# A change to a kernel

A Trainium2 kernel in raw Bass. Each change is traced through the code before it is run; then its result is given, and at the end why.

## The inputs

From the reference program:

~~~python
kernel_name = 'mk_xattn_ffn_d2_seqx_r8_e7f5ba'
~~~

The reference program's inputs, by name, type and shape:

~~~text
x: float32 [16, 128, 256]
ctx_2048: float32 [16, 128, 256]
mask_Bx1x2048_fk1: float32 [16, 1, 256]
L0_xattn_ssm_kernel: float32 [16, 256]
L0_xattn_D: float32 [16]
L0_ffn_gate_w: float32 [1024, 256]
L0_ffn_gate_b: float32 [1024]
L0_ffn_val_w: float32 [1024, 256]
L0_ffn_val_b: float32 [1024]
L0_ffn_out_w: float32 [256, 1024]
L0_ffn_out_b: float32 [256]
L1_xattn_Wq: float32 [128, 128]
L1_xattn_bq: float32 [128]
L1_xattn_Wk: float32 [128, 128]
L1_xattn_bk: float32 [128]
L1_xattn_Wv: float32 [128, 128]
L1_xattn_bv: float32 [128]
L1_ffn_Wc: float32 [512, 256]
L1_ffn_temperature: float32 []
L1_ffn_genes: float32 [512, 32]
L1_ffn_Wd: float32 [256, 32]
L1_ffn_Wu: float32 [256, 32]
L1_ffn_norm_w: float32 [256]
L1_ffn_scale: float32 []
~~~

## The kernel

This version passes the check below. Parts that the changes do not touch are left out, as marked.

~~~python
from contextlib import ExitStack
import concourse.bass as bass
from concourse import mybir
F32 = mybir.dt.float32
BF16 = mybir.dt.bfloat16
U32 = mybir.dt.uint32
ALU = mybir.AluOpType
ACT = mybir.ActivationFunctionType
AX = mybir.AxisListType
P = 128
MAGIC = 12582912.0
LN_EPS = 1e-5
RMS_EPS = 1.1920928955078125e-07
NEG = 1000000.0
GONE = -1.0e30
TOPK = 32
PER = 8
GAMMA_AT = 7
def split3(eng, whole, rest, parts):
    eng.tensor_copy(parts[0], whole)
    eng.drain()
    eng.tensor_tensor(rest, whole, parts[0], ALU.subtract)
    eng.drain()
    eng.tensor_copy(parts[1], rest)
    eng.drain()
    return eng.tensor_tensor(parts[2], rest, parts[1], ALU.subtract)
def build(nc, a, out):
    B, C, L = a["x"].shape
    H, HD = a["ssm"].shape[0], C // a["ssm"].shape[0]
    HID = a["gate_w"].shape[0]
# ... lines 31 to 36 stand in the diff
    SEQUENCES = [("x", 0), ("x", 1), ("ctx", 0), ("ctx", 1)] + [(kind, n) for n in range(2, B // 2) for kind in ("x", "ctx")]
    TERM_Q, TERM_K = (0, 0, 0, 1, 1, 2), (0, 1, 2, 0, 1, 0)
    NT = len(TERM_Q)
    GRP, HALF = H // 2, P // 2
    ROWS = HD * NT
    ROW_MASK, ROW_MAX = ROWS, ROWS + NT
    K_MAX, K_ALL = ROWS + NT, ROWS + NT + 3
    assert C == P and L == 2 * P and HD == 8 and K_ALL <= HALF and KG * GD == P
    scr_toep = nc.dram_tensor("scr_toep", [H, P + L], F32, kind="Internal").ap()
    scr_q = nc.dram_tensor("scr_q", [2, P, NT, L], BF16, kind="Internal").ap()
    scr_k = nc.dram_tensor("scr_k", [2, P, NT, L], BF16, kind="Internal").ap()
    scr_mask = nc.dram_tensor("scr_mask", [B, 2, NT, L], BF16, kind="Internal").ap()
    scr_o = nc.dram_tensor("scr_o", [2, H, HD + 1, L], F32, kind="Internal").ap()
    scr_r = nc.dram_tensor("scr_r", [2, H, L], F32, kind="Internal").ap()
    with ExitStack() as ctx:
        def sb(name, shape, dt=F32):
            return ctx.enter_context(nc.sbuf_tensor(name, shape, dt))
        def sem(name):
            return ctx.enter_context(nc.semaphore(name))
        pairs = [ctx.enter_context(nc.psum_tensor(f"pair{i}", [P, 1024], F32)) for i in range(2)]
        banks = [pair[:, 512 * i:512 * (i + 1)] for pair in pairs for i in range(2)]
        banks += [ctx.enter_context(nc.psum_tensor(f"bank{i}", [P, 512], F32)) for i in range(4, 8)]
        ident = sb("ident", [P, P])
        ident16 = sb("ident16", [P, P], BF16)
        half_neg = sb("half_neg", [P, 16])
        wgvT = sb("wgvT", [P, KL, 2 * HID], BF16)
        woT = sb("woT", [P, KH, L], BF16)
        wqkvT = sb("wqkvT", [P, 3, P])
        wcT = sb("wcT", [P, KL, G])
        wduT = sb("wduT", [P, 2 * L])
        genes = sb("genes", [P, KG, GD])
        b6 = sb("b6", [P, 2 * HID], BF16)
        gammas = sb("gammas", [P, 3])
        inv_gammas = sb("inv_gammas", [P, 3])
        out_b = sb("out_b", [P, L])
        bv0 = sb("bv0", [P, C])
        bqk = sb("bqk", [P, 2])
        temp_scale = sb("temp_scale", [P, 2])
# ... lines 75 to 85 left out
        mask_rows = sb("mask_rows", [B, L])
        aug = sb("aug", [B, 2, L])
        aug_rest = sb("aug_rest", [B, 2, L])
        aug_parts = sb("aug_parts", [B, 2, 3, L], BF16)
        abs_sum = sb("abs_sum", [P, 3])
        one_rows = sb("one_rows", [3, GRP, L], BF16)
        stat6_all = sb("stat6_all", [P, B, 6])
        mv_all = sb("mv_all", [P, B, 2])
        rstd_all = sb("rstd_all", [P, B])
        shift_all = sb("shift_all", [P, B])
# ... lines 96 to 102 left out
        ctx_all = sb("ctx_all", [P, B, L])
# ... lines 104 to 132 left out
        mask32_all = sb("mask32_all", [P, B, 32])
# ... lines 134 to 158 left out
        x3 = ring(3, "qT", [P, L])
        xr = ring(3, "qT", [P, L])
        xrT = inside("qT", [P, KL, P])
        down = inside("qT", [P, L])
        logits = ring(2, "toep", [P, G])
        left = inside("toep", [P, G])
        e_all = inside("toep", [P, G])
        e_left = inside("toep", [P, G])
        w_top = inside("toep", [P, G])
        wT = inside("toep", [P, KG, P])
        dx = inside("toep", [P, L])
        dxu = inside("toep", [P, L])
        res = [sb(f"res{k}", [P, L]) for k in range(2)]
        best = sb("best", [P, TOPK])
        best_e = sb("best_e", [P, TOPK])
        exprT = sb("exprT", [P, P])
        made = {}
        def s(name):
            if name not in made:
                made[name] = ctx.enter_context(nc.semaphore(name))
            return made[name]
        (MEAN1, VAR1, RSTD1, NM1, MEAN2, VAR2, RSTD2, NM2, MEAN3, VAR3, RSTD3, NM3, QX, SX, SG, KAPPA, QH, RH, SH, SO,
         NB, WS, RS, R0) = range(24)
        def col(b, n, m=1):
            return st[:, b % 2, n:n + m]
        bank16 = [b[:].bitcast(BF16) for b in banks]
        M, SC, O, X5, X6, X7 = pairs[0], pairs[1], banks[4], banks[5], banks[6], banks[7]
        tops = [slice(HALF * j, HALF * j + K_MAX) for j in range(2)]
        stacks = [slice(HALF * j, HALF * j + K_ALL) for j in range(2)]
        turn5, turn6, turn7, turn_o = {}, {}, {}, {}
        def live(b):
            return 0 <= b < B
        block = ctx.enter_context(nc.Block())
        @block.tensor
        def _(pe):
            pe.wait_ge(s("ident_ready"), 1)
            pe.sem_inc(s("ident_ready"), -1)
            def sequence(n):
# ... lines 197 to 200 left out
                else:
                    pe.wait_ge(s("mirrored"), at + 1)
                    batches = [res[b][:] for b in range(2)]
# ... lines 204 to 281 left out
            def take6(*user):
                if turn6:
                    pe.wait_ge(s("x6_free"), len(turn6))
                else:
                    pe.wait_ge(s("seq_T0_taken"), B // 2)
                turn6[user] = len(turn6) + 1
            def take7(*user):
                if turn7:
                    pe.wait_ge(s("x7_free"), len(turn7))
                else:
                    pe.wait_ge(s("seq_T1_taken"), B // 2)
                turn7[user] = len(turn7) + 1
# ... lines 294 to 297 left out
            def transpose_y(b):
# ... lines 299 to 302 left out
                for sh in range(KL):
                    mm = pe.transpose(X7[:, sh * P:(sh + 1) * P], yT[:, b // QB, sh, b % QB, :], ident[:])
# ... lines 305 to 363 left out
            def project_v(b):
# ... lines 365 to 371 left out
                for sh in range(KL):
                    cols = slice(sh * P, (sh + 1) * P)
                    pe.matmul(X7[:, cols], ctx_m[b % NC][:, cols], wqkvT[:, 2, :], start=True, stop=False)
                    mm = pe.matmul(X7[:, cols], mask_b[b % NC][:, cols], bv0[:], start=False, stop=True)
# ... lines 376 to 406 left out
            def values(b, q):
                if not live(b):
                    return
                if q == 0:
                    pe.wait_ge(s("x7_free"), turn7["v", b])
# ... lines 412 to 424 left out
                    at = th * P
                    mm = pe.transpose(bank16[4][0:6 * GRP, at:at + P],
                                      nm_parts[:, th].rearrange("p j n g -> p (j n g)"), ident16[:])
                mm.then_inc(s("nm_T_ready"), 1)
            def transpose_xr(b):
                if not live(b):
                    return
                pe.wait_ge(s("xr_ready"), b + 1)
                take7("xr", b)
                for n in range(KL):
                    mm = pe.transpose(X7[:, n * P:(n + 1) * P], xr[b % 3][:, n * P:(n + 1) * P], ident[:])
                mm.then_inc(s("xrT_filled"), 1)
            def logits_product(b):
                if not live(b):
                    return
                take7("logits", b)
                for k in range(KL):
                    mm = pe.matmul(X7[:], xrT[:, k, :], wcT[:, k, :], start=(k == 0), stop=(k == KL - 1))
                mm.then_inc(s("logits_filled"), 1)
            def transpose_weights(b):
                if not live(b):
                    return
                pe.wait_ge(s("w_ready"), b + 1)
                take7("weights", b)
                for k in range(KG):
                    mm = pe.transpose(X7[:, k * P:(k + 1) * P], w_top[:, k * P:(k + 1) * P], ident[:])
                mm.then_inc(s("wT_filled"), 1)
            def expressed(b):
                if not live(b):
                    return
                take7("expressed", b)
                for k in range(KG):
                    mm = pe.matmul(X7[GD * k:GD * (k + 1), 0:P], genes[:, k, :], wT[:, k, :], start=True, stop=True)
                mm.then_inc(s("expr_filled"), 1)
            def down_up(b):
# ... lines 460 to 466 stand in the diff
                gate(m - 2, 0)
                logits_product(m - 10)
                maxima(m - 7, 1)
                value(m - 2, 0)
                later_convolve(m - 2, 0)
                transpose_y(m)
                later_convolve(m - 2, 1)
                gate(m - 2, 1)
                scores(m - 8, 0)
                later_convolve(m - 2, 2)
                out_weights(m - 1)
                value(m - 2, 1)
                maxima(m - 7, 2)
                transpose_weights(m - 11)
                scores(m - 8, 1)
                later_convolve(m - 2, 3)
                project_qk(m - 5)
                projection_weights(m - 1)
                maxima(m - 7, 3)
                scores(m - 8, 2)
                transpose_xq(m - 1)
                later_convolve(m - 2, 4)
                values(m - 8, 0)
                scores(m - 8, 3)
                maxima(m - 7, 4)
                expressed(m - 11)
                scores(m - 8, 4)
                values(m - 8, 1)
                later_convolve(m - 2, 5)
                maxima(m - 7, 5)
                scores(m - 8, 5)
                down_up(m - 11)
                ffn_product(m - 3)
                scores(m - 8, 6)
                maxima(m - 7, 6)
# ... lines 502 to 511 left out
            for m in range(18, B + 11):
# ... lines 513 to 537 left out
                down_up(m - 11)
# ... lines 539 to 549 left out
        def _(sp):
# ... lines 551 to 592 left out
            for n, src in enumerate((a["temperature"], a["scale"])):
                sp.dma_start(temp_scale[:, n:n + 1], bass.AP(src.tensor, 0, [[0, P], [1, 1]])).then_inc(s("small_in"), 16)
# ... lines 595 to 607 left out
            for run in (3, 2, 1):
                terms = slice(first, first + run)
                sp.dma_start(scr_mask[:, 0, terms, :], aug_parts[:, 0, TERM_Q[first]:TERM_Q[first] + 1, :].broadcast_to([B, run, L])
# ... lines 611 to 628 left out
            def load_x(b):
                if not live(b):
                    return
                if b >= 2:
                    sp.wait_ge(s("x7_free"), turn7["y", b - 2])
# ... lines 634 to 725 left out
            def write_result(b):
                if not live(b):
                    return
                sp.wait_ge(s("res_ready"), b + 1)
                sp.dma_start(out[b], res[b % 2][:]).then_inc(s(f"res{b % 2}_out"), 16)
# ... lines 731 to 743 left out
            for m in range(18, B + 14):
# ... lines 745 to 754 left out
            for k in range(2):
                sp.wait_ge(s(f"res{k}_out"), 16 * (B // 2))
        @block.gpsimd
        def _(pool):
# ... lines 759 to 770 left out
            pool.tensor_tensor(toep_row[:, P:P + 1], toep_row[:, P:P + 1], d_col[:], ALU.add).then_inc(
# ... lines 772 to 777 left out
            def rstd_quarter(q):
                batches = slice(QB * q, QB * (q + 1))
                pool.wait_ge(s("var_quarter_ready"), q + 1)
                pool.tensor_scalar(rstd_all[:, batches], mv_all[:, batches, 1], LN_EPS, 1.0, ALU.add, ALU.mult)
                pool.drain()
                return pool.tensor_tensor(rstd_all[:, batches], rstd_all[:, batches], half_neg[:, 0:QB], ALU.pow)
            def shift_quarter(q):
# ... lines 785 to 787 left out
                pool.tensor_tensor(shift_all[:, batches], mv_all[:, batches, 0], rstd_all[:, batches], ALU.mult)
                pool.drain()
                pool.tensor_scalar(shift_all[:, batches], shift_all[:, batches], -1.0, 0.0, ALU.mult, ALU.add
# ... lines 791 to 800 left out
            def split_mask():
                pool.wait_ge(s("mask_rows_in"), 16)
                pool.tensor_scalar(aug[:, 0, :], mask_rows[:], -NEG, 0.0, ALU.mult, ALU.add)
                pool.tensor_scalar(aug[:, 1, :], mask_rows[:], -1.0, 1.0, ALU.mult, ALU.add)
# ... lines 805 to 807 left out
            def split_bias():
                pool.wait_ge(s("bias_in"), 32)
                pool.wait_ge(s("gammas_ready"), 1)
                for n in range(2):
                    pool.tensor_scalar(bias_nat[:, n, :], bias_nat[:, n, :], inv_gammas[0:16, n:n + 1], 1.0, ALU.mult, ALU.mult)
# ... lines 813 to 817 left out
            def products(u):
# ... lines 819 to 825 left out
                pool.tensor_tensor(kv[u % 2][:], ch.unsqueeze(3).broadcast_to(shape), ch.unsqueeze(2).broadcast_to(shape),
                                   ALU.mult).then_inc(s("kv_ready"), 1)
# ... lines 828 to 845 left out
            def normalise(b, src, dst, mean, out_col, scale, add, done):
                pool.tensor_scalar(col(b, out_col), col(b, mean + 1), scale, add, ALU.mult, ALU.add)
                pool.tensor_scalar(col(b, out_col + 1), col(b, mean), -1.0, 1.0, ALU.mult, ALU.mult)
                pool.drain()
                pool.tensor_tensor(col(b, out_col), col(b, out_col), half_neg[:, 0:1], ALU.pow)
                pool.drain()
                pool.tensor_scalar(dst, src, col(b, out_col + 1), col(b, out_col), ALU.add, ALU.mult).then_inc(s(done), 1)
# ... lines 853 to 859 left out
            def add_output_bias(b):
                if not live(b):
                    return
                pool.wait_ge(s("x7_free"), turn7["y", b])
                if b >= 2:
                    pool.wait_ge(s("x5_free"), turn5["ffn", b - 2])
                pool.tensor_tensor(x1b[b % 2], x1[b % 2], out_b[:], ALU.add).then_inc(s("x1b_ready"), 1)
            def quantise_x(b):
# ... lines 868 to 870 left out
                pool.tensor_scalar(xq[b % 2], xq[b % 2], col(b, SX), MAGIC, ALU.mult, ALU.add).then_inc(s("xq_ready"), 1)
            def scale_parts(b):
# ... lines 873 to 879 left out
                pool.tensor_copy(s6[k][:, 0:3], col(b, SX).broadcast_to([P, 3]))
                pool.tensor_scalar(col(b, SG), col(b, QX), gammas[:, 0:1], 0.5, ALU.mult, ALU.mult)
                pool.drain()
                pool.tensor_tensor(col(b, R0), col(b, SX), s6[k][:, 0:1], ALU.subtract)
                pool.tensor_scalar(col(b, KAPPA), col(b, QX), gammas[:, 1:2], col(b, SG), ALU.mult, ALU.mult)
                pool.drain()
                pool.tensor_copy(s6[k][:, 3:5], col(b, R0).broadcast_to([P, 2]))
                pool.drain()
                pool.tensor_tensor(s6[k][:, 5:6], col(b, R0), s6[k][:, 3:4], ALU.subtract).then_inc(s("s6_ready"), 1)
            def gate_times_value(b, half):
# ... lines 890 to 894 left out
                pool.tensor_tensor(h, h, val[half], ALU.mult).then_inc(s("hid_ready"), 1)
            def output_scale(b):
# ... lines 897 to 899 left out
                pool.tensor_scalar(col(b, SO), col(b, QH), gammas[:, 2:3], 1.0 / 127.0, ALU.mult, ALU.mult
# ... lines 901 to 907 left out
                normalise(b, x2[:, b % 6, :], xn2, MEAN2, RSTD2, 1.0, LN_EPS, "xn2_ready")
            def mask_context(b):
                if not live(b):
                    return
                k = b % NC
                pool.wait_ge(s(f"ctx{k}_loaded"), 32 * (b // NC + 1))
                pool.tensor_tensor(ctx_m[k], ctx_m[k], mask_b[k][:], ALU.mult).then_inc(s("ctx_m_ready"), 1)
            def split_qk(b):
                if not live(b):
                    return
                k = b % 2
                pool.wait_ge(s("x6_free"), turn6["qk", b])
                if b >= 2:
                    pool.wait_ge(s(f"parts{k}_written"), 16 * 6 * (b // 2))
                split3(pool, qk, qk_rest, [qk_parts[k][:, n, :, :] for n in range(3)]).then_inc(s("qk_parts_ready"), 1)
            def split_maxima(b):
                if not live(b):
                    return
                pool.wait_ge(s("max_free"), GRP * (b + 1))
                if b >= 1:
                    pool.wait_ge(s("nm_T_ready"), b)
                split3(pool, neg_max.rearrange("p t (g j) -> p t j g", j=2),
                       nm_rest.rearrange("p t (g j) -> p t j g", j=2), [nm_parts[:, :, :, n, :] for n in range(3)]
                       ).then_inc(s("nm_parts_ready"), 1)
            def add_attention(b):
                if not live(b):
                    return
                k = b % 2
                pool.wait_ge(s(f"o_nat{k}_loaded"), 32 * (b // 2 + 1))
                pool.tensor_tensor(o_nat[k], o_nat[k], o_den[k], ALU.mult)
                pool.drain()
                pool.tensor_tensor(x3[b % 3], x2[:, b % 6, :], o_nat[k], ALU.add).then_inc(s("x3_ready"), 1)
            def normalise_x3(b):
                if not live(b):
                    return
# ... lines 943 to 963 stand in the diff
                    pool.wait_ge(s(f"res{b % 2}_out"), 16 * (b // 2))
                pool.tensor_tensor(res[b % 2][:], dxu, x3[b % 3], ALU.add).then_inc(s("res_ready"), 1)
            for m in range(18):
                final_sum(m - 12)
                later_products(m - 2, 0)
                add_output_bias(m - 2)
                later_products(m - 2, 1)
                scale_parts(m - 1)
                later_products(m - 2, 2)
                chosen_weights(m - 11)
                later_products(m - 2, 3)
                output_scale(m - 3)
                quantise_x(m - 1)
                later_products(m - 2, 4)
                gate_times_value(m - 2, 0)
                later_products(m - 2, 5)
                gate_times_value(m - 2, 1)
                later_products(m - 2, 6)
                later_products(m - 2, 7)
                split_qk(m - 5)
                mask_context(m - 4)
                add_attention(m - 9)
                normalise_x1(m)
                down_times_xr(m - 11)
                normalise_x3(m - 9)
                split_maxima(m - 7)
                normalise_x2(m - 4)
            for m in range(18, B + 12):
                add_output_bias(m - 2)
                scale_parts(m - 1)
                final_sum(m - 12)
                chosen_weights(m - 11)
                gate_times_value(m - 2, 0)
                quantise_x(m - 1)
                output_scale(m - 3)
# ... lines 999 to 1008 left out
        def _(act):
# ... lines 1010 to 1018 left out
            def mirror_context(n):
# ... lines 1020 to 1023 left out
                for b in range(2):
                    mm = act.activation(res[b][:].rearrange("p (k l) -> p k l", l=P),
                                        ctx_all[:, 2 * n + b, :].rearrange("p (k l) -> p k l", l=P)[:, :, ::-1], ACT.Copy)
                mm.then_inc(s("mirrored"), 1)
            def normalise_pair(n):
                act.wait_ge(s("shift_ready"), 2 * n // QB)
                for b in (2 * n, 2 * n + 1):
                    mm = act.activation(x_all[:, b, :], x_all[:, b, :], ACT.Identity, scale=rstd_all[:, b:b + 1],
                                        bias=shift_all[:, b:b + 1])
# ... lines 1033 to 1050 left out
            def quantise_weights(n):
                act.activation(w_raw[:, n, :], w_raw[:, n, :], ACT.Copy, scale=inv_gammas[:, n:n + 1], bias=MAGIC)
                act.drain()
                act.activation(w_int[n][:], w_raw[:, n, :], ACT.Sign, bias=neg_magic[:]).then_inc(s("w_int_ready"), 1)
# ... lines 1055 to 1069 left out
            def copy_projection_weights(m):
# ... lines 1071 to 1073 left out
                act.activation(wqkvT[:, 0, :], banks[0][:, 0:P], ACT.Copy, scale=QK_SCALE)
                act.activation(wqkvT[:, 1:3, :].rearrange("p n c -> p (n c)"), banks[0][:, P:3 * P], ACT.Copy)
                act.wait_ge(s("clear_act"), 1)
                act.activation(wduT[:], banks[1][:], ACT.Copy).then_inc(s("w_T_taken"), 1)
            def copy_choice_weights(m):
# ... lines 1079 to 1081 left out
                for dk in range(KL):
                    mm = act.activation(wcT[:, dk, :], banks[dk][:], ACT.Copy, scale=norm_cols[:, dk:dk + 1])
# ... lines 1084 to 1097 left out
            def copy_xqT(b):
# ... lines 1099 to 1101 left out
                act.activation(xqT.rearrange("p k t -> p (k t)"), X5[:, 0:L], ACT.Copy, bias=-MAGIC)
                act.activation(s6T, bank16[5][:, 2 * L:2 * L + P], ACT.Copy).then_inc(s("x5_free"), 1)
            def tanh_gate(b, half):
# ... lines 1105 to 1107 left out
                act.activation(tanh_g, X5[:], ACT.Tanh, scale=col(b, SG)).then_inc(s("tanh_ready"), 1)
# ... lines 1109 to 1115 left out
            def quantise_hidden(b):
# ... lines 1117 to 1119 left out
                for half in range(2):
                    cols = slice(512 * half, 512 * (half + 1))
                    act.activation(hid[:, cols], hid[:, cols], ACT.Copy, scale=col(b, SH), bias=MAGIC
                                   ).then_inc(s("hq_ready"), 1)
            def copy_hidden_T(b, half):
# ... lines 1125 to 1128 left out
                act.activation(hqT[:, 4 * half:4 * half + 4, :].rearrange("p k t -> p (k t)"), bank[:], ACT.Copy,
                               bias=-MAGIC).then_inc(s(free), 1)
            def value_operand(b):
# ... lines 1132 to 1136 left out
                act.activation(v_aug[b % 2][:, :, :, 0:HD], X7[:, 0:L].rearrange("p (k h d) -> p k h d", h=H, d=HD), ACT.Copy
                               ).then_inc(s("x7_free"), 1)
# ... lines 1139 to 1145 left out
            def exps(b, g):
                if not live(b):
                    return
                done = 4 * b + g // 2 - 1
                act.wait_ge(s("scores_ready"), GRP * b + g + 1)
                if g % 2 == 0 and done >= 1:
                    act.wait_ge(s("o_ready"), done)
                act.activation(probs[g % 4].rearrange("p j l -> p (j l)"), SC[:], ACT.Exp).then_inc(s("scores_free"), 1)
            def collect(b, q):
                if not live(b):
                    return
                act.wait_ge(s("o_ready"), 4 * b + q + 1)
                if q == 0 and b >= 1:
                    act.wait_ge(s(f"o{(b - 1) % 2}_written"), 64 * ((b - 1) // 2 + 1))
                act.activation(o_quad[:, q, :], O[:, 0:L], ACT.Copy).then_inc(s("o_free"), 1)
            def copy_xrT(b):
                if not live(b):
                    return
                act.wait_ge(s("xrT_filled"), b + 1)
                act.activation(xrT.rearrange("p k t -> p (k t)"), X7[:, 0:L], ACT.Copy).then_inc(s("x7_free"), 1)
            def copy_logits(b):
                if not live(b):
                    return
                act.wait_ge(s("logits_filled"), b + 1)
                if b >= 2:
                    act.wait_ge(s("best_struck"), 4 * (b - 2) + 1)
                act.activation(logits[b % 2], X7[:], ACT.Copy).then_inc(s("x7_free"), 1)
            def exp_logits(b):
                if not live(b):
                    return
                act.wait_ge(s("nb_ready"), b + 1)
                if b >= 1:
                    act.wait_ge(s("w_ready"), b)
                act.activation(e_all, logits[b % 2], ACT.Exp, bias=col(b, NB), scale=temp_scale[:, 0:1])
            def exp_left(b):
# ... lines 1181 to 1187 stand in the diff
                if not live(b):
                    return
                act.wait_ge(s("wT_filled"), b + 1)
                act.activation(wT.rearrange("p k t -> p (k t)"), X7[:], ACT.Copy).then_inc(s("x7_free"), 1)
            def copy_exprT(b):
                if not live(b):
                    return
                act.wait_ge(s("expr_filled"), b + 1)
                act.activation(exprT[:], X7[:, 0:P], ACT.Copy).then_inc(s("x7_free"), 1)
# ... lines 1197 to 1203 stand in the diff
                act.activation(down, X7[:, 0:L], ACT.Tanh, scale=col(b, RS)).then_inc(s("down_ready"), 1)
            for m in range(18):
                copy_xqT(m - 3)
                exps(m - 10, 3)
                collect(m - 10, 0)
                copy_projection_weights(m - 4)
                exps(m - 10, 4)
                copy_exprT(m - 13)
                collect(m - 10, 1)
                exps(m - 10, 5)
                quantise_hidden(m - 4)
                tanh_down(m - 13)
                exps(m - 10, 6)
                collect(m - 10, 2)
                exps(m - 10, 7)
                exp_logits(m - 12)
                copy_xrT(m - 11)
                copy_hidden_T(m - 4, 0)
                collect(m - 10, 3)
                copy_hidden_T(m - 4, 1)
                value_operand(m - 8)
                copy_max_rows(m - 9)
                tanh_gate(m - 3, 0)
                exp_left(m - 12)
                copy_logits(m - 11)
                copy_value(m - 3, 0)
                tanh_gate(m - 3, 1)
                exps(m - 9, 0)
                copy_value(m - 3, 1)
                copy_out_weights(m)
                exps(m - 9, 1)
# ... lines 1235 to 1241 stand in the diff
                copy_exprT(m - 13)
                collect(m - 10, 1)
                copy_xqT(m - 3)
                exps(m - 10, 5)
                tanh_down(m - 13)
                exps(m - 10, 6)
                quantise_hidden(m - 4)
                exps(m - 10, 7)
                collect(m - 10, 2)
                exp_logits(m - 12)
                copy_xrT(m - 11)
                collect(m - 10, 3)
                copy_hidden_T(m - 4, 0)
                copy_hidden_T(m - 4, 1)
                value_operand(m - 8)
                copy_max_rows(m - 9)
                tanh_gate(m - 3, 0)
                exp_left(m - 12)
                copy_logits(m - 11)
                tanh_gate(m - 3, 1)
                copy_value(m - 3, 0)
                exps(m - 9, 0)
                copy_value(m - 3, 1)
# ... lines 1265 to 1270 stand in the diff
                dve.wait_ge(s(f"x_quarter{q}_in"), 16)
                for b in range(QB * q, QB * (q + 1)):
                    dve.bn_stats(stat6_all[:, b, :], x_all[:, b, :])
                dve.drain()
                for b in range(QB * q, QB * (q + 1)):
                    dve.bn_aggr(mv_all[:, b, :], stat6_all[:, b, :])
                dve.drain().then_inc(s("var_quarter_ready"), 1)
            def copy_sequence(kind, n):
                i = SEQUENCES.index((kind, n))
                to = (qT if kind == "x" else cT)[:, n // 2, :, 2 * n % QB:2 * n % QB + 2, :]
                dve.wait_ge(s(f"seq_T{i % 2}_ready"), i // 2 + 1)
                dve.tensor_copy(to.rearrange("p s b c -> p b s c"),
                                banks[6 + i % 2][:].rearrange("p (b s c) -> p b s c", b=2, c=C)
                                ).then_inc(s(f"seq_T{i % 2}_taken"), 1)
                if kind == "ctx" and n % 2:
                    dve.drain().then_inc(s("ctx_T_ready"), 1)
            moments(0)
            dve.wait_ge(s("rstd_ready"), 1)
            for b in range(QB):
                mm = dve.tensor_scalar(x_all[:, b, :], x_all[:, b, :], mv_all[:, b, 0:1], rstd_all[:, b:b + 1],
                                       ALU.subtract, ALU.mult)
                if b % 2:
                    mm.then_inc(s("xn_ready"), 1)
            for kind, n in SEQUENCES[0:4]:
                copy_sequence(kind, n)
            moments(1)
            def apply_query(u):
                q, h = u // H, u % H
                heads = slice(h * HD, (h + 1) * HD)
                dve.wait_ge(s("conv_ready"), u + 1)
                if h == 0:
                    dve.wait_ge(s("seq_T0_taken"), 2 * q + 2 if q else 1)
                if u == 0:
                    dve.wait_ge(s("seq_T1_taken"), 1)
                if u >= 2:
                    dve.wait_ge(s("terms_summed"), u - 1)
                qh = qT[:, q].rearrange("p s b c -> p (s b) c")[:, :, heads]
                dve.tensor_tensor(prod[u % 2][:], banks[2 + u % 2][:].rearrange("p (r j i) -> p r j i", j=HD, i=HD),
                                  qh.unsqueeze(2).broadcast_to([P, KL * QB, HD, HD]), ALU.mult).then_inc(s("conv_free"), 1)
            def sum_terms(u):
# ... lines 1311 to 1313 left out
                dve.tensor_reduce(yT[:, q].rearrange("p s b c -> p (s b) c")[:, :, heads], prod[u % 2][:], AX.X, ALU.add
# ... lines 1315 to 1323 left out
            for u in range(H):
# ... lines 1325 to 1330 left out
                if u == GAMMA_AT:
                    dve.wait_ge(s("gamma_sum_ready"), 1)
                    dve.tensor_scalar(gammas[:], X5[:, 0:3], 1.0 / (HID * L), 1e-5, ALU.mult, ALU.max)
# ... lines 1334 to 1339 left out
            for k in range(KL):
                up = wdu_raw[:, 1, k].rearrange("p r g -> p (r g)")
                dve.tensor_scalar(up, up, norm_cols[:, k:k + 1], temp_scale[:, 1:2],
                                  ALU.mult, ALU.mult)
            dve.tensor_scalar(temp_scale[:, 0:1], temp_scale[:, 0:1], 0.1, None, ALU.max)
            dve.tensor_scalar(bqk[:, 0:1], bqk[:, 0:1], QK_SCALE, None, ALU.mult)
            dve.drain()
            dve.reciprocal(temp_scale[:, 0:1], temp_scale[:, 0:1])
# ... lines 1348 to 1352 left out
            def moments_of(b, n, mean, done):
                dve.wait_ge(s(f"st6_{n}_ready"), b + 1)
                dve.bn_aggr(col(b, mean, 2), st6[:, n, :]).then_inc(s(done), 1)
            def first_sum(b):
# ... lines 1357 to 1363 left out
                dve.tensor_tensor(x1[b % 2], X7[:, 0:L], x_b[b % 2][:], ALU.add).then_inc(s("x7_free"), 1)
            def gather_x1(b):
                if not live(b):
                    return
                dve.wait_ge(s("x7_free"), turn7["y", b])
# ... lines 1369 to 1373 left out
            def largest_x(b):
# ... lines 1375 to 1380 left out
                dve.tensor_reduce(col(b, QX), xq[b % 2], AX.X, ALU.max, apply_absolute_value=True
                                  ).then_inc(s("largest_x_ready"), 1)
            def quantum_x(b):
# ... lines 1384 to 1386 left out
                dve.tensor_scalar(col(b, QX), col(b, QX), 1e-5, 1.0 / 127.0, ALU.max, ALU.mult).then_inc(s("qx_ready"), 1)
            def scale_x(b):
# ... lines 1389 to 1391 left out
                dve.reciprocal(col(b, SX), col(b, QX)).then_inc(s("sx_ready"), 1)
            def open_gate(b, half):
# ... lines 1394 to 1398 left out
                dve.scalar_tensor_tensor(hid[:, 512 * half:512 * (half + 1)], tanh_g, 1.0, X5[:], ALU.add, ALU.mult
                                         ).then_inc(s("x5_free"), 1)
            def largest_hidden(b):
# ... lines 1402 to 1406 left out
                dve.tensor_reduce(col(b, QH), hid, AX.X, ALU.max, apply_absolute_value=True
                                  ).then_inc(s("largest_hidden_ready"), 1)
            def quantum_hidden(b):
# ... lines 1410 to 1412 left out
                dve.tensor_scalar(col(b, QH), col(b, QH), col(b, KAPPA), 1e-5, ALU.mult, ALU.max).then_inc(s("qh_ready"), 1)
            def inverse_hidden(b):
# ... lines 1415 to 1417 left out
                dve.reciprocal(col(b, RH), col(b, QH)).then_inc(s("rh_ready"), 1)
            def scale_hidden(b):
# ... lines 1420 to 1422 left out
                dve.tensor_scalar(col(b, SH), col(b, RH), col(b, KAPPA), 127.0, ALU.mult, ALU.mult).then_inc(s("sh_ready"), 1)
            def second_sum(b):
# ... lines 1425 to 1431 left out
                dve.scalar_tensor_tensor(x2[:, b % 6, :], X5[:, 0:L], col(b, SO), x1b[b % 2], ALU.mult, ALU.add
# ... lines 1433 to 1444 left out
            def bias_and_mask_qk(b):
# ... lines 1446 to 1451 left out
                dve.scalar_tensor_tensor(qk[:, 1, :], mask_b[k][:], bqk[:, 1:2], X6[:, L:2 * L], ALU.mult, ALU.add)
                dve.scalar_tensor_tensor(qk[:, 0, :], X6[:, 0:L], bqk[:, 0:1], mask_b[k][:], ALU.add, ALU.mult
# ... lines 1454 to 1469 left out
            def mask_denominators(b):
# ... lines 1471 to 1476 left out
                dve.tensor_tensor(den32[k][:], den32[k][:], mask32_all[:, b, :], ALU.mult).then_inc(s("den_ready"), 1)
            def gather_x3(b):
                if not live(b):
                    return
                dve.wait_ge(s("x3_ready"), b + 1)
                gather(b, 2, x3[b % 3], "var3_ready")
            def moments_x3(b):
                if not live(b):
                    return
                if b >= 2:
                    dve.wait_ge(s("xr_ready"), b - 1)
                moments_of(b, 2, MEAN3, "var3_ready")
            def top_first(b):
                if not live(b):
                    return
                dve.wait_ge(s("x7_free"), turn7["logits", b])
                if b >= 1:
                    dve.wait_ge(s("exs_ready"), b)
                dve.max(best[:, 0:8], logits[b % 2]).then_inc(s("best_found"), 1)
            def top_bias(b):
                if not live(b):
                    return
                dve.wait_ge(s("best_found"), 4 * b + 1)
                dve.tensor_scalar(col(b, NB), best[:, 0:1], temp_scale[:, 0:1], -1.0, ALU.mult, ALU.mult).then_inc(
                    s("nb_ready"), 1)
            def top_strike(b, r):
                if not live(b):
                    return
                dve.wait_ge(s("best_found"), 4 * b + r + 1)
                dve.match_replace(left, best[:, 8 * r:8 * r + 8], logits[b % 2] if r == 0 else left, GONE
                                  ).then_inc(s("best_struck"), 1)
            def top_next(b, r):
                if not live(b):
                    return
                dve.wait_ge(s("best_struck"), 4 * b + r)
                dve.max(best[:, 8 * r:8 * r + 8], left).then_inc(s("best_found"), 1)
            def inverse_weight_sum(b):
                if not live(b):
# ... lines 1515 to 1523 stand in the diff
                dve.scalar_tensor_tensor(dxu, X7[:, L:2 * L], col(b, RS), dx, ALU.mult, ALU.mult).then_inc(
                    s("x7_free"), 1)
            for m in range(18):
                later_sum(m - 3, 2)
                later_query(m - 3, 3)
                bias_and_mask_qk(m - 6)
                later_sum(m - 3, 3)
                maxima(m - 8, 3)
                later_query(m - 3, 4)
                top_next(m - 11, 1)
                inverse_weight_sum(m - 12)
                maxima(m - 8, 4)
                later_sum(m - 3, 4)
                top_strike(m - 11, 1)
                largest_hidden(m - 3)
                later_query(m - 3, 5)
                quantum_hidden(m - 3)
                maxima(m - 8, 5)
                inverse_hidden(m - 3)
                top_next(m - 11, 2)
                scale_hidden(m - 3)
                gather_x3(m - 10)
                later_sum(m - 3, 5)
                maxima(m - 8, 6)
                moments_x3(m - 10)
                second_sum(m - 4)
                later_query(m - 3, 6)
                top_bias(m - 11)
                down_times_up(m - 12)
                gather_x2(m - 4)
                maxima(m - 8, 7)
                moments_x2(m - 4)
                later_sum(m - 3, 6)
                top_strike(m - 11, 2)
                later_query(m - 3, 7)
                largest_x(m - 1)
                top_next(m - 11, 3)
                quantum_x(m - 1)
                maxima(m - 7, 0)
                scale_x(m - 1)
                later_sum(m - 3, 7)
                top_strike(m - 11, 3)
                open_gate(m - 2, 0)
                later_query(m - 2, 0)
                maxima(m - 7, 1)
                top_first(m - 10)
                later_sum(m - 2, 0)
                first_sum(m)
                later_query(m - 2, 1)
                top_strike(m - 10, 0)
                gather_x1(m)
                later_sum(m - 2, 1)
                open_gate(m - 2, 1)
                moments_x1(m)
                inverse_denominators(m - 9)
# ... lines 1579 to 1585 stand in the diff
                largest_hidden(m - 3)
                maxima(m - 8, 4)
                top_next(m - 11, 1)
                quantum_hidden(m - 3)
                top_strike(m - 11, 1)
                inverse_hidden(m - 3)
                maxima(m - 8, 5)
                top_next(m - 11, 2)
                gather_x3(m - 10)
                scale_hidden(m - 3)
                top_bias(m - 11)
                moments_x3(m - 10)
                maxima(m - 8, 6)
                second_sum(m - 4)
                down_times_up(m - 12)
                maxima(m - 8, 7)
                gather_x2(m - 4)
                moments_x2(m - 4)
                largest_x(m - 1)
                top_strike(m - 11, 2)
                top_next(m - 11, 3)
                quantum_x(m - 1)
                top_strike(m - 11, 3)
                scale_x(m - 1)
                maxima(m - 7, 0)
                open_gate(m - 2, 0)
                maxima(m - 7, 1)
                first_sum(m)
                open_gate(m - 2, 1)
                top_first(m - 10)
                inverse_denominators(m - 9)
                gather_x1(m)
                maxima(m - 7, 2)
# ... lines 1619 to 1624 stand in the diff
           L1_xattn_bk="bk", L1_xattn_Wv="wv", L1_xattn_bv="bv", L1_ffn_Wc="wc", L1_ffn_temperature="temperature",
           L1_ffn_genes="genes", L1_ffn_Wd="wd", L1_ffn_Wu="wu", L1_ffn_norm_w="norm_w", L1_ffn_scale="scale")
def kernel(**inputs):
    import numpy as np
    import concourse.bacc as bacc
    from concourse.bass_utils import run_bass_kernel_spmd
    nc = bacc.Bacc("TRN2", target_bir_lowering=False, num_devices=1)
    arrays, aps = {}, {}
    for name, short in _IN.items():
        v = np.ascontiguousarray(inputs[name])
        if v.ndim == 0:
            v = v.reshape(1)
        if short == "ssm":
            v = np.concatenate([np.zeros((v.shape[0], P), v.dtype), v], axis=1)
        arrays["in_" + short] = v
        aps[short] = nc.dram_tensor("in_" + short, v.shape, mybir.dt.from_np(v.dtype), kind="ExternalInput").ap()
    shape = inputs["x"].shape
    out = nc.dram_tensor("out_x", shape, F32, kind="ExternalOutput").ap()
    build(nc, aps, out)
    r = run_bass_kernel_spmd(nc, [arrays], core_ids=[0])
    return r.results[0]["out_x"]
~~~

## The check

Each version is built for the chip and then run in the instruction-level simulator with its race detector on. The run must end, and the outputs must be finite and agree with the reference within bounds. A version can fail by a data race, a semaphore race, a deadlock, NaN or inf, wrong values, a read of memory that it has not written, or a refusal by the build. The simulator fills memory that was never written with NaN and refuses most reads of bytes that still belong to an earlier tile.

## Change 1, to the kernel above

~~~diff
--- before.py
+++ after.py
@@ -31,6 +31,7 @@
     G, GD = a["genes"].shape
     KL, KH, KG = L // P, HID // P, G // P
     QB, UNITS = B // 4, 4 * H
+    LAST = 1
     NC = 4
     QK_SCALE = 1.0 / float(HD) ** 0.5
     TOEP_AT = (0, 2, 4, 8, 12, 16)
@@ -460,7 +461,8 @@
                 if not live(b):
                     return
                 take7("down_up", b)
-                pe.matmul(X7[:], exprT[:], wduT[:], start=True, stop=True).then_inc(s("down_up_filled"), 1)
+                pe.matmul(X7[:, 0:L], exprT[:], wduT[:, 0:L], start=True, stop=True).then_inc(s("down_filled"), 1)
+                pe.matmul(X7[:, L:2 * L], exprT[:], wduT[:, L:2 * L], start=True, stop=True).then_inc(s("up_filled"), 1)
             for m in range(18):
                 maxima(m - 7, 0)
                 transpose_maxima(m - 8)
@@ -943,21 +945,21 @@
                 pool.wait_ge(s("var3_ready"), b + 1)
                 normalise(b, x3[b % 3], xr[b % 3], MEAN3, RSTD3, 1.0 + RMS_EPS, RMS_EPS * LN_EPS, "xr_ready")
             def chosen_weights(b):
-                if not live(b):
-                    return
-                pool.wait_ge(s("exs_ready"), b + 1)
+                if not 0 <= b < B - LAST:
+                    return
+                pool.wait_ge(s("left_ready"), b + 1)
                 if b >= 1:
                     pool.wait_ge(s("wT_filled"), b)
                 pool.tensor_tensor(w_top, e_all, e_left, ALU.subtract).then_inc(s("w_ready"), 1)
             def down_times_xr(b):
-                if not live(b):
+                if not 0 <= b < B - LAST:
                     return
                 pool.wait_ge(s("down_ready"), b + 1)
                 if b >= 1:
                     pool.wait_ge(s("x7_free"), turn7["down_up", b - 1])
                 pool.tensor_tensor(dx, down, xr[b % 3], ALU.mult).then_inc(s("dx_ready"), 1)
             def final_sum(b):
-                if not live(b):
+                if not 0 <= b < B - LAST:
                     return
                 pool.wait_ge(s("x7_free"), turn7["down_up", b])
                 if b >= 2:
@@ -1181,7 +1183,7 @@
                 if not live(b):
                     return
                 act.wait_ge(s("best_struck"), 4 * (b + 1))
-                act.activation(e_left, left, ACT.Exp, bias=col(b, NB), scale=temp_scale[:, 0:1])
+                act.activation(e_left, left, ACT.Exp, bias=col(b, NB), scale=temp_scale[:, 0:1]).then_inc(s("left_ready"), 1)
                 act.activation(best_e[:], best[:], ACT.Exp, bias=col(b, NB), scale=temp_scale[:, 0:1],
                                accum_out=col(b, WS)).then_inc(s("exs_ready"), 1)
             def copy_wT(b):
@@ -1197,7 +1199,7 @@
             def tanh_down(b):
                 if not live(b):
                     return
-                act.wait_ge(s("down_up_filled"), b + 1)
+                act.wait_ge(s("down_filled"), b + 1)
                 act.wait_ge(s("rs_ready"), b + 1)
                 if b >= 1:
                     act.wait_ge(s("dx_ready"), b)
@@ -1235,7 +1237,7 @@
                 copy_wT(m - 12)
                 copy_choice_weights(m - 4)
                 exps(m - 9, 2)
-            for m in range(18, B + 13):
+            for m in range(18, B + 11):
                 exps(m - 10, 3)
                 collect(m - 10, 0)
                 exps(m - 10, 4)
@@ -1265,6 +1267,13 @@
                 exps(m - 9, 1)
                 exps(m - 9, 2)
                 copy_wT(m - 12)
+            copy_exprT(B - 2)
+            exp_logits(B - 1)
+            tanh_down(B - 2)
+            exp_left(B - 1)
+            copy_wT(B - 1)
+            copy_exprT(B - 1)
+            tanh_down(B - 1)
         @block.vector
         def _(dve):
             def moments(q):
@@ -1515,9 +1524,21 @@
                     return
                 dve.wait_ge(s("exs_ready"), b + 1)
                 dve.reciprocal(col(b, RS), col(b, WS)).then_inc(s("rs_ready"), 1)
+            def last_chosen_weights(b):
+                dve.wait_ge(s("left_ready"), b + 1)
+                dve.wait_ge(s("wT_filled"), b)
+                dve.tensor_tensor(w_top, e_all, e_left, ALU.subtract).then_inc(s("w_ready"), 1)
+            def last_down_times_xr(b):
+                dve.wait_ge(s("down_ready"), b + 1)
+                dve.tensor_tensor(dx, down, xr[b % 3], ALU.mult).then_inc(s("dx_ready"), 1)
+            def last_sum(b):
+                dve.wait_ge(s("x7_free"), turn7["down_up", b])
+                dve.wait_ge(s(f"res{b % 2}_out"), 16 * (b // 2))
+                dve.tensor_tensor(res[b % 2][:], dxu, x3[b % 3], ALU.add).then_inc(s("res_ready"), 1)
             def down_times_up(b):
                 if not live(b):
                     return
+                dve.wait_ge(s("up_filled"), b + 1)
                 dve.wait_ge(s("dx_ready"), b + 1)
                 if b >= 1:
                     dve.wait_ge(s("res_ready"), b)
@@ -1579,7 +1600,7 @@
                 maxima(m - 7, 2)
                 mask_denominators(m - 9)
                 later_query(m - 2, 2)
-            for m in range(18, B + 12):
+            for m in range(18, B + 10):
                 bias_and_mask_qk(m - 6)
                 maxima(m - 8, 3)
                 inverse_weight_sum(m - 12)
@@ -1619,6 +1640,21 @@
                 mask_denominators(m - 9)
                 top_strike(m - 10, 0)
                 moments_x1(m)
+            inverse_weight_sum(B - 2)
+            top_next(B - 1, 1)
+            top_strike(B - 1, 1)
+            top_bias(B - 1)
+            for r in (2, 3):
+                top_next(B - 1, r)
+                if r == 2:
+                    top_strike(B - 1, 2)
+            top_strike(B - 1, 3)
+            down_times_up(B - 2)
+            last_chosen_weights(B - 1)
+            inverse_weight_sum(B - 1)
+            last_down_times_xr(B - 1)
+            down_times_up(B - 1)
+            last_sum(B - 1)
 _IN = dict(x="x", ctx_2048="ctx", mask_Bx1x2048_fk1="mask", L0_xattn_ssm_kernel="ssm", L0_xattn_D="d",
            L0_ffn_gate_w="gate_w", L0_ffn_gate_b="gate_b", L0_ffn_val_w="val_w", L0_ffn_val_b="val_b",
            L0_ffn_out_w="out_w", L0_ffn_out_b="out_b", L1_xattn_Wq="wq", L1_xattn_bq="bq", L1_xattn_Wk="wk",
~~~

### Trace

1. The hunks in order.
 - Constant `LAST = 1`.
 - PE `down_up`: one 512-column matmul becomes two of L = 256 columns into X7. They increment `down_filled` and `up_filled` in place of `down_up_filled`.
 - Pool: `chosen_weights` waits on `left_ready` instead of `exs_ready`. It, `down_times_xr` and `final_sum` stop at b = B-2.
 - ACT `exp_left`: the e_left activation increments `left_ready`.
 - ACT `tanh_down` waits on `down_filled`.
 - ACT second loop ends at B+11 instead of B+13, followed by seven tail calls.
 - DVE: three new functions do the last batch's w_top, dx and res. `down_times_up` also waits on `up_filled`.
 - DVE second loop ends at B+10 instead of B+12, followed by a tail.

2. Are ACT calls lost? The dropped trips are m = B+11 and B+12. Offset -13 gives `copy_exprT` and `tanh_down` for B-2 and B-1. Offset -12 gives `exp_logits`, `exp_left` and `copy_wT` for B-1. Offsets -11, -10 and -9 are dead. The tail holds exactly these seven calls.

3. Are DVE calls lost? The dropped trips are m = B+10 and B+11. Offset -12 gives `inverse_weight_sum` and `down_times_up` for B-2 and B-1. Offset -11 gives `top_next`, `top_strike` and `top_bias` for B-1. Offset -10 is dead, since `top_first(B-1)` and `top_strike(B-1, 0)` ran at m = B+9. The tail holds all of them.

4. Do the top-k counts hold in the tail? With b = B-1, best_found is 4b+1 and best_struck 4b+1 on entry. `top_next(b,1)` waits for struck 4b+1. The first strike of the tail waits for found 4b+2. `top_bias` waits for found 4b+1. Then next 2 waits for struck 4b+2, strike 2 for found 4b+3, next 3 for struck 4b+3 and strike 3 for found 4b+4. Each count is reached by the call before it, and best_struck ends at 4B, which `exp_left(B-1)` wants.

5. Does the tail deadlock? DVE gets through its strikes with no help from ACT beyond exs_ready B-1, which ACT's m = B+10 gives.
 - ACT: `copy_exprT(B-2)` needs expr_filled B-1 from PE m = B+9. `exp_logits(B-1)` needs nb_ready B (DVE, before its blocking calls) and w_ready B-1 (Pool, b = B-2).
 - ACT `tanh_down(B-2)` needs rs_ready B-1, which is the first DVE tail call. Pool then makes dx for B-2, and DVE `down_times_up(B-2)` frees X7.
 - ACT `exp_left(B-1)` gives left_ready B, and DVE `last_chosen_weights` gives w_ready B. PE transposes, and ACT `copy_wT(B-1)` follows.
 - PE `expressed`, ACT `copy_exprT`, PE `down_up(B-1)`, then ACT `tanh_down(B-1)` with rs_ready B from DVE and dx_ready B-1 from Pool. DVE then makes dx, dxu and res.
 The chain closes without a cycle. Some of PE's second loop is left out, but `down_up(m - 11)` reaches B-1 at m = B+10.

6. Do two engines' increments make a wait ambiguous?
 - `w_ready`: Pool gives 1..B-1. DVE gives B only after left_ready B, and ACT reached that after waiting w_ready B-1.
 - `dx_ready`: DVE's increment follows down_ready B, which followed ACT's wait for dx_ready B-1.
 - `res_ready`: `last_sum` follows `down_times_up(B-1)`, which waited for res_ready B-1.
 All three are ordered. SP's last `write_result` waits for B and gets it.

7. Are the moved reads safe? e_all and e_left are both ACT writes before left_ready. ACT is strict FIFO and the increment is on the e_left instruction itself. Their next writes sit behind `exp_logits`' wait on w_ready. Overwriting w_top is covered by wT_filled B-1. xr[(B-1)%3] was finished before PE's `xr_ready` wait for b+1, and PE's later chain leads to down_ready B. x3 is covered by `gather_x3`'s wait on x3_ready B. dxu in `last_sum` is covered by the wait on x7_free turn "down_up", B-1, which the producing instruction increments. For res, 16*((B-1)//2) is the B/2-1 earlier odd stores, as B is even.

8. Does the earlier w_ready expose col WS or best? `top_first(b)` still waits on exs_ready b, and `inverse_weight_sum` on exs_ready b+1. No reader of best_e or WS used w_ready for that. That suspicion goes away.

9. Now the split product. PE issues `pe.matmul(X7[:, 0:L], ...)` with down_filled, then `pe.matmul(X7[:, L:2 * L], ...)` with up_filled. X7 is banks[7], one [P, 512] F32 tensor: 2 KiB per partition, so both halves share one bank and all four quadrants. Does the second matmul's `start=True` harm the first half? It clears written-bits of the whole bank but not data, and nothing accumulates later, so values stay. The operands are legal slices of 256 columns.

10. Who reads X7 after down_filled? `act.activation(down, X7[:, 0:L], ACT.Tanh, ...)` waits for down_filled b+1, rs_ready b+1 and, for b >= 1, dx_ready b. Could one of those imply up_filled b+1? rs_ready comes from `inverse_weight_sum`, which depends on exs_ready only. dx_ready b belongs to the previous batch. ACT never waits on up_filled. At b = 0, down_filled reaches 1 as the first matmul completes while the second is just streaming 256 columns into the same bank. ACT may start its 128-partition read then. The same holds for a middle b and for B-1.

11. Does disjoint columns save it? The Trainium skill's PSUM page says a TensorE write and a ScalarE read in one bank and quadrant at once raise PSUM_COLLISION, whether the bytes are the same or disjoint columns, and that guarding must be by bank. The removed form had one increment after the whole bank was written, so this overlap is new. rs_ready could come late and hide it in time, but no wait orders the pair.

12. DVE's read of X7[:, L:2L] waits on up_filled and on dx_ready b+1, which follows `tanh_down(b)`. No conflict there. PE's next user waits for x7_free, after both reads.

13. Weighing: no deadlock, no ambiguous count and no wrong value was found. The only fault is the unordered pair in bank 7, the up matmul's write against the tanh read, met from b = 0 on. The forecast is a race report for a PSUM bank conflict. The remaining doubt is whether disjoint columns of a bank are reported by the detector.

Verdict before the run: it fails with a data race (chance of passing: 30 in 100).

### Result

The version failed with a data race.

~~~text
PsumBankConflict: PSUM bank conflict (core 0): Activation READ(bank7) and the earlier PE WRITE(bank7) both use PSUM bank 7, partitions 0-31, and nothing orders them: the earlier instruction is PE instruction #1077 and engine Activation is only synchronized with PE instructions through #1076.
Prior Instruction I-1615 :  PE Matmult out=[dt.float32@bank7_set+256:[[512, 128], [1, 256]]] in=[dt.float32@wduT_set+256:[[512, 128], [1, 256]], dt.float32@exprT_set:[[128, 128], [1, 128]]] start_tensor_calc=True stop_tensor_calc=True tile_size=(128, 128) tile_position=(0, 0)  update:S[up_filled]++1
Current Instruction I-6578 : ACT Activation wait:S[rs_ready]>=1 out=[dt.float32@qT_set+3840:[[4096, 128], [1, 256]]] in=[dt.float32@bank7_set:[[512, 128], [1, 256]], 0, dt.float32@st_set+22:[[48, 128], [1, 1]], 0] func=ActivationFunctionType.Tanh  update:S[down_ready]++1
~~~

## Trying a fix

Steps 9 to 11 found this fault. PE #1077, at `bank7_set+256` with `up_filled`, is the up matmul; `tanh_down`'s ACT read is synchronized only through #1076, the down matmul. Tanh needs a wait on `up_filled`, since both halves use bank 7.

~~~diff
--- before.py
+++ after.py
@@ -1201,4 +1201,5 @@
                     return
                 act.wait_ge(s("down_filled"), b + 1)
+                act.wait_ge(s("up_filled"), b + 1)
                 act.wait_ge(s("rs_ready"), b + 1)
                 if b >= 1:
~~~

ACT now reads bank 7 only after PE's second matmul of the same batch. DVE's later read still follows `down_ready` and `dx_ready`, so it cannot meet the tanh. PE alone raises `up_filled`, in order, so two waiting engines leave its counts clear, and `down_up(b)` issues both matmuls without needing `tanh_down(b)`, so no cycle appears. The remaining risk is a fault in the rewritten tails, which the stop at the first batch could have hidden. Chance of passing: 88 in 100.

The patched version passed the check.

The run confirms that waiting on `up_filled` orders bank 7's tanh read after both matmuls, and it showed no second fault in the tails; the patched version was not run on a chip. The patch cures the fault and gives up the overlap of tanh with the up matmul. The `down_filled` wait is now redundant, because PE completes its matmuls in order. A single 512-column matmul would also mend it.

## Why change 1 failed

The deciding rule is in the Trainium skill's PSUM page and in the message: two engines on one bank and quadrant must be ordered, whatever the columns. Before the change, `down_up_filled` came from the one matmul that wrote all 512 columns, so the wait for it covered the whole bank.

A chip would be exposed too: by that page, an actual overlap raises `PSUM_COLLISION` (status 1004) and mostly returns wrong data to readers. Whether `rs_ready` comes late enough to hide it was not run on a chip.

The trace in hindsight. The forecast of the failure was right. Steps 9 to 11 decided it, and they hold: the by-bank rule applies despite disjoint columns.

The recount agrees with steps 2, 4 and 5: seven ACT tail calls, `best_struck` ending at 4B, and `down_up` reaching B-1 at m = B+10.

Step 5 rested in part on the left-out lines of PE's second loop, as it said. The result settles step 13's doubt: the detector does report disjoint columns of a bank. The patched version keeps the two matmuls, the two tails, the `left_ready` move and the DVE versions of the last batch, so its pass supports steps 2 to 8 in the simulator. The trace named no second fault, and the run of the patched version showed none.

To carry over. When one matmul into a PSUM bank is split into two with separate increments, check that each other engine's access to either half is ordered against every PE write into that bank and quadrant, either before it or after it, and not just after the write of its own columns.
